# A change to a kernel

A Trainium2 kernel in raw Bass. Each change is traced through the code before it is run; then its result is given, and at the end why.

## The inputs

From the reference program:

~~~python
kernel_name = 'mk_adj_resnorm_d1_adj_r2_04494c'
_drawn_inputs = setup_inputs
def setup_inputs(seed: int=0):
    np.random.seed(seed)
    _w = jnp.asarray
    def _rec_inputs():
        import jax
        import jax.numpy as jnp
        _gk = jax.random.key(seed)
        x = -0.001003 + 1 * jax.random.normal(jax.random.fold_in(_gk, 1), (4096, 128), jnp.float32)
        _a = jax.random.bernoulli(jax.random.fold_in(_gk, 2), 0.00390625, (4096, 4096))
        adj = _a.astype(jnp.int32)
        return (x, adj)
    x, adj = _rec_inputs()
    def _L0_gnn_setup():
        import jax, jax.numpy as jnp
        import numpy as np
        IN_FEATURES = 128
        OUT_FEATURES = 128
        N_HEADS = 4
        N_HIDDEN = OUT_FEATURES // N_HEADS
        N_NODES = 3072
        SLOPE = 0.01
        MASK_VAL = -9000000000000000.0
        key = jax.random.key(seed)
        k1, k2, k3, k4 = jax.random.split(key, 4)
        h = jax.random.normal(k1, (N_NODES, IN_FEATURES), dtype=jnp.float32)
        adj_mat = jax.random.randint(k2, (N_NODES, N_NODES), 0, 2, dtype=jnp.int32)
        W = jax.random.normal(k3, (IN_FEATURES, N_HIDDEN * N_HEADS), dtype=jnp.float32) * (1.414 * np.sqrt(2.0 / (IN_FEATURES + N_HIDDEN * N_HEADS)))
        a = jax.random.normal(k4, (N_HEADS, 2 * N_HIDDEN, 1), dtype=jnp.float32) * (1.414 * np.sqrt(2.0 / (2 * N_HIDDEN + 1)))
        return {'h': h, 'adj_mat': adj_mat, 'W': W, 'a': a}
    _L0_gnn_all = _L0_gnn_setup()
    _L0_gnn_in = {k: v for k, v in _L0_gnn_all.items() if k in ('W', 'a')}
    del _L0_gnn_all
    return {'x': x, 'adj': adj, 'L0_gnn_W': _L0_gnn_in['W'], 'L0_gnn_a': _L0_gnn_in['a']}
def setup_inputs(seed=0):
    import zlib
    import numpy as np
    out = dict(_drawn_inputs(seed))
    spreads = {}
    factors = {}
    for name, (base, spread) in spreads.items():
        noise = np.random.default_rng([zlib.crc32(name.encode()), seed]).standard_normal(out[name].shape)
        drawn = base * np.exp(spread * noise) if base else spread * noise
        out[name] = jnp.asarray(drawn.astype(out[name].dtype))
    for name, factor in factors.items():
        out[name] = (out[name] * factor).astype(out[name].dtype)
    return out
~~~

## The kernel

This version passes the check below. Parts that the changes do not touch are left out, as marked.

~~~python
import concourse.bass as bass
from concourse import mybir
from contextlib import ExitStack
def graph_attention_residual_norm(
    nc: bass.Bass,
    x: bass.AP,
    adj: bass.AP,
    W: bass.AP,
    a: bass.AP,
    score_rows: bass.AP,
    out: bass.AP,
):
# ... lines 13 to 16 left out
    u32 = mybir.dt.uint32
    u8 = mybir.dt.uint8
    ALU = mybir.AluOpType
    ACT = mybir.ActivationFunctionType
    AX = mybir.AxisListType
    N, F = x.shape
    H = a.shape[0]
    D = F // H
    K = D + 1
    PARTS = 3
    KP = PARTS * K
    P = 128
    R = 2
    B = N // (P * R)
    T = B * R
    GT = 4
    GB = GT // R
    G = T // GT
    CH = 1024
    NCH = N // CH
    NT = CH // P
    HB = B // 2
    HALF = N // 2
    STEPS = 2 * NT
    GROUPS = H * G
    ALLG = NCH * GROUPS
    ACC = 6
    PER = 2
    BANK = 512
    NB_ACC = NT // PER
    READS = NB_ACC // 2
# ... lines 48 to 70 stand in the diff
        return bool(BY_MATMUL[g % len(BY_MATMUL)])
    def act_stores(k):
        return k < STEPS or k % STEPS in ACT_STORES
    def stores_before(k, by_act):
        return sum(act_stores(i) == by_act for i in range(k))
    act_before = [0]
    dve_before = [0]
    j_groups = [g for g in range(ALLG) if not j_by_matmul(g)]
    j_before = [0]
    for g in range(ALLG):
        act_before.append(act_before[-1] + GT - dve_tiles(g))
        dve_before.append(dve_before[-1] + dve_tiles(g))
        j_before.append(j_before[-1] + (not j_by_matmul(g)))
    def bank_of(s, j):
        return ((s % H) * NB_ACC + j) % ACC
    def reads_before(s, j):
        had = [(s0, j0) for s0 in range(s) for j0 in range(NB_ACC) if bank_of(s0, j0) == bank_of(s, j)]
        return had[-1][0] * READS + had[-1][1] // 2 + 1 if had else None
    ctx = ExitStack()
    with ctx:
        def sb(name, shape, dt):
            return ctx.enter_context(nc.sbuf_tensor(name, shape, dt))
        def pb(name, shape, dt):
            return ctx.enter_context(nc.psum_tensor(name, shape, dt))
        def sem(name):
            return ctx.enter_context(nc.semaphore(name))
        adj_rows = sb("adj_rows", [P, 2, HALF], i32)
        edge_rows = sb("edge_rows", [P, 2, HALF], fp8)
        edges = sb("edges", [P, 2, G, GB * CH * R], u8)
        above = sb("above", [P, CSLOTS, GB * CH * R], u8)
        ij = sb("ij", [P, ISLOTS + JSLOTS, GB * CH * R], u8)
        imat, jmat = ij[:, 0:ISLOTS, :], ij[:, ISLOTS:, :]
        weights = sb("weights", [P, T + 1, H, 2 * KP], bf16)
        srow = sb("srow", [P, 2, CH], fp32)
        heads = sb("heads", [P, NT, H, K], fp32)
        joined = sb("joined", [P, NT, 2, K], fp32)
        y = sb("y", [P, NT, F], fp32)
        rden = sb("rden", [P, NT, H], fp32)
        stats = sb("stats", [P, NT, 6], fp32)
        moments = sb("moments", [P, NT, 2], fp32)
        rstd = sb("rstd", [P, NT], fp32)
        power = sb("power", [P, NT], fp32)
        ident = sb("ident", [P, P], fp32)
        ident16 = sb("ident16", [P, P], bf16)
        ones = sb("ones", [P, P], bf16)
        onesf = sb("onesf", [H, P], fp32)
        wraw = sb("wraw", [P, F], fp32)
        avec = sb("avec", [P, H, 2, D], fp32)
        wprod = sb("wprod", [P, H, 2, D], fp32)
        wa = sb("wa", [P, 2, H], fp32)
        wx = sb("wx", [P, H * K + H], fp32)
        xsum = sb("xsum", [P, XSUMS], fp32)
        t = sb("t", [P, T, H], fp32)
        tneg = sb("tneg", [P, T, H], fp32)
        tbig = sb("tbig", [P, T, H], fp32)
        eA = sb("eA", [P, T, H], fp32)
        eB = sb("eB", [P, T, H], fp32)
        ab = sb("ab", [P, T, H, 2], fp32)
        tmax = sb("tmax", [P, H], fp32)
        tcol = sb("tcol", [H, 1], fp32)
        tdiag = sb("tdiag", [H, H], fp32)
# ... lines 132 to 155 stand in the diff
        def columns(i, j):
            first = (i // R) * CH * R + i % R
            if j is None:
                return slice(first, first + CH * R - R + 1, R)
            return slice(first + j * P * R, first + (j + 1) * P * R - R + 1, R)
        def start_bank(u):
# ... lines 162 to 177 stand in the diff
        wx_ready = sem("wx_ready")
# ... lines 179 to 184 stand in the diff
        a_residual1, a_residual2 = sem("a_residual1"), sem("a_residual2")
        b_product = sem("b_product")
        b_residual1, b_residual2 = sem("b_residual1"), sem("b_residual2")
        b_high = sem("b_high")
        a_middle, b_middle = sem("a_middle"), sem("b_middle")
        a_split, b_split = sem("a_split"), sem("b_split")
        mean_split = sem("mean_split")
        rows_converted = sem("rows_converted")
        words_turned = sem("words_turned")
        stored_act, stored_dve = sem("stored_act"), sem("stored_dve")
        act_above, dve_above = sem("act_above"), sem("dve_above")
        i_ready, j_ready = sem("i_ready"), sem("j_ready")
        group_summed = sem("group_summed")
        sums_read = sem("sums_read")
# ... lines 199 to 212 stand in the diff
        x_tiles = x.rearrange("(b q r) f -> q b (r f)", q=P, r=R)
        x_rows = x.rearrange("(c b q r) f -> c q b r f", c=NCH, q=P, r=R)
        out_rows = out.rearrange("(c b q r) f -> c q b r f", c=NCH, q=P, r=R)
        y_rows = y[:, :, :].rearrange("p (b r) f -> p b r f", r=R)
# ... lines 217 to 230 stand in the diff
                c, h = s // H, s % H
                if s >= 2:
                    sp.wait_ge(act_above, act_before[(s - 1) * G])
# ... lines 234 to 258 stand in the diff
                    sp.wait_ge(y_out, 16 * c)
                    sp.dma_start(y_rows, x_rows[c]).then_inc(y_in, 16)
            sp.wait_ge(y_normed, NCH)
            sp.dma_start(out_rows[NCH - 1], y_rows).then_inc(y_out, 16)
            sp.wait_ge(y_out, 16 * NCH)
        @block.gpsimd
        def _(pool):
            made = [0]
            def link(ins):
                made[0] += 1
                ins.then_inc(pool_chain, 1)
                pool.wait_ge(pool_chain, made[0])
            link(pool.memset(ident[:, :], 0.0))
            pool.affine_select(out=ident[:, :], in_=ident[:, :], compare_op=ALU.not_equal, fill=1.0,
                               base=0, pattern=[[-1, P]], channel_multiplier=1).then_inc(ident_ready, 1)
            pool.wait_ge(ident_ready, 1)
            link(pool.tensor_copy(ident16[:, :], ident[:, :]))
            link(pool.memset(ones[:, :], 1.0))
            link(pool.memset(power[:, :], -0.5))
            link(pool.memset(meanw[:, :, :], 0.0))
# ... lines 279 to 295 stand in the diff
                pool.tensor_tensor(rstd[:, :], rstd[:, :], power[:, :], ALU.pow).then_inc(rstd_ready, 1)
        @block.scalar
        def _(act):
# ... lines 299 to 307 stand in the diff
                         ).then_inc(stored_act, 1)
            for k in range(N // BANK):
                act.wait_ge(start_filled, U_XT + k + 1)
# ... lines 311 to 364 stand in the diff
            def link(ins):
                made[0] += 1
                ins.then_inc(dve_chain, 1)
                dve.wait_ge(dve_chain, made[0])
            def convert(k):
                dve.wait_ge(adj_in[k % 2], 16 * (k // 2 + 1))
                if k >= 2:
                    dve.wait_ge(words_turned, k - 1)
                nc.vector.tensor_scalar(edge_rows[:, k % 2, :], adj_rows[:, k % 2, :], 0.0, EDGE,
                                        ALU.is_gt, ALU.mult, saturate=False).then_inc(rows_converted, 1)
            def store_edges(k):
# ... lines 376 to 383 stand in the diff
                                      ).then_inc(stored_dve, 1)
            dve.wait_ge(w_in, 16)
            dve.wait_ge(a_in, 16)
            w3 = wraw[:, :].rearrange("p (h d) -> p h d", h=H)
            link(nc.vector.tensor_tensor(wprod[:, :, :, :], w3.unsqueeze(2).broadcast_to([P, H, 2, D]),
                                         avec[:, :, :, :], ALU.mult))
            link(nc.vector.tensor_reduce(wa[:, :, :].rearrange("p k h -> p h k"), wprod[:, :, :, :], AX.X, ALU.add))
            by_head = wx[:, 0:H * K].rearrange("p (h k) -> p h k", h=H)
# ... lines 392 to 400 stand in the diff
            nc.vector.memset(h1[:, :, :, D], 1.0)
            dve.wait_ge(consts_ready, 1)
            dve.wait_ge(start_filled, U_MEAN + 1)
            link(nc.vector.tensor_scalar(meanw[0:XSUMS, :, :].rearrange("p h k -> p (h k)"),
                                         start_bank(U_MEAN)[0:XSUMS, 0:H * K], TINY, None,
                                         ALU.mult))
            link(nc.vector.memset(meanw[0:XSUMS, :, D], TINY * (N // XSUMS)))
            dve.wait_ge(start_filled, U_TMAX + 1)
            link(nc.vector.tensor_reduce(tcol[:, :], start_bank(U_TMAX)[0:H, 0:P], AX.X, ALU.max))
            nc.vector.tensor_scalar(tdiag[:, :], ident[0:H, 0:H], tcol[:, :], None,
                                    ALU.mult).then_inc(tdiag_ready, 1)
            dve.sem_inc(start_read_dve, 2)
            nc.vector.tensor_scalar(tneg[:, :, :], t[:, :, :], -1.0, None, ALU.mult)
            nc.vector.tensor_scalar(tbig[:, :, :], t[:, :, :], BIG, None, ALU.mult).then_inc(t_ready, 1)
            both = weights[:, T, :, :].rearrange("p h (z c k) -> p h z c k", z=2, k=K)
            for part in range(PARTS):
                link(nc.vector.tensor_copy(both[:, :, :, part, :], meanw[:, :, :].unsqueeze(2).broadcast_to([P, H, 2, K])))
# ... lines 418 to 424 stand in the diff
            for to in (eA, eB):
# ... lines 426 to 481 stand in the diff
                                               above[:, g % CSLOTS, :].bitcast(u32), I_SHIFT,
                                               edges[:, c % 2, b, :].bitcast(u32), ALU.logical_shift_left,
                                               ALU.bitwise_and).then_inc(i_ready, 1)
            def make_j(g):
                c, b = g // GROUPS, g % G
                n = j_before[g]
                dve.wait_ge(i_ready, g + 1)
                if n >= JSLOTS:
                    dve.wait_ge(group_summed, j_groups[n - JSLOTS] + 1)
                nc.vector.tensor_tensor(jmat[:, n % JSLOTS, :].bitcast(u32), imat[:, g % ISLOTS, :].bitcast(u32),
                                        edges[:, c % 2, b, :].bitcast(u32), ALU.bitwise_xor).then_inc(j_ready, 1)
            def join(s):
                c, h = s // H, s % H
                dve.wait_ge(group_summed, (s + 1) * G)
                for i in range(READS):
                    first = bank_of(s, 2 * i)
                    view = acc[:, first:first + 2, :, :].rearrange("p b j (z c k) -> p (b j) z k c", z=2, k=K)
                    nc.vector.tensor_reduce(joined[:, i * NT // READS:(i + 1) * NT // READS, :, :], view, AX.X,
                                            ALU.add).then_inc(sums_read, 1)
                dve.wait_ge(sums_read, (s + 1) * READS)
                if s == 0:
                    dve.wait_ge(exp_done, 3)
                rows = ab[:, c * NT:(c + 1) * NT, h, :]
                link(nc.vector.tensor_tensor(joined[:, :, :, :], joined[:, :, :, :],
                                             rows.unsqueeze(3).broadcast_to([P, NT, 2, K]), ALU.mult))
                link(nc.vector.tensor_tensor(heads[:, :, h, :], joined[:, :, 0, :], joined[:, :, 1, :], ALU.add))
            def finish(c, part):
                if part == 0:
                    link(nc.vector.reciprocal(rden[:, :, :], heads[:, :, :, D]))
                    link(nc.vector.tensor_tensor(heads[:, :, :, 0:D], heads[:, :, :, 0:D],
                                                 rden[:, :, :].unsqueeze(3).broadcast_to([P, NT, H, D]), ALU.mult))
                    dve.wait_ge(y_in, 16 * (c + 1))
                    y4 = y[:, :, :].rearrange("p j (h d) -> p j h d", h=H)
                    link(nc.vector.tensor_tensor(y4, y4, heads[:, :, :, 0:D], ALU.add))
                    for j in range(NT):
                        last = nc.vector.bn_stats(stats[:, j, :], y[:, j, :])
                    link(last)
                    for j in range(NT):
                        last = nc.vector.bn_aggr(moments[:, j, :], stats[:, j, :])
                    last.then_inc(moments_ready, 1)
                else:
                    dve.wait_ge(rstd_ready, c + 1)
                    for j in range(NT):
                        last = nc.vector.tensor_scalar(y[:, j, :], y[:, j, :], moments[:, j, 0:1], rstd[:, j:j + 1],
                                                       ALU.subtract, ALU.mult)
                    last.then_inc(y_normed, 1)
            compare(0)
            for g in range(ALLG):
                c, gc, b, s = g // GROUPS, g % GROUPS, g % G, g // G
# ... lines 531 to 541 stand in the diff
                    make_j(g)
                if c and gc in FINISH_AT:
                    finish(c - 1, FINISH_AT.index(gc))
            join(NCH * H - 1)
            finish(NCH - 1, 0)
            finish(NCH - 1, 1)
        @block.tensor
        def _(pe):
            def turn_words(k):
                pe.wait_ge(rows_converted, k + 1)
                if k >= 2:
                    was_stored(pe, k - 2)
                for b in range(HB):
                    last = nc.tensor.transpose(tr[k % 2][:, b * P:(b + 1) * P],
                                               edge_rows[:, k % 2, b * P * R:(b + 1) * P * R].bitcast(bf16),
                                               ident16[:, :])
                last.then_inc(words_turned, 1)
            def free_bank(u):
                if u >= ACC:
# ... lines 561 to 568 stand in the diff
                last.then_inc(start_filled, 1)
# ... lines 570 to 578 stand in the diff
                    k = 2 * p + z
# ... lines 580 to 585 stand in the diff
            pe.wait_ge(tmax_ready, 1)
            nc.tensor.transpose(to[0:H, 0:P], tmax[:, :], ident[:, :]).then_inc(start_filled, 1)
# ... lines 588 to 608 stand in the diff
                    pe.wait_ge(a_split, h + 1)
                    pe.wait_ge(b_split, h + 1)
                pe.wait_ge(i_ready, g + 1)
                if not j_by_matmul(g):
                    pe.wait_ge(j_ready, j_before[g + 1])
                for j in range(NT):
                    bank = bank_of(s, j // PER)
                    if b == 0 and j % PER == 0:
                        had = reads_before(s, j // PER)
                        if had:
                            pe.wait_ge(sums_read, had)
                        nc.tensor.matmul(acc[:, bank, :, :], ones[:, :],
                                         weights[:, T, h, :].unsqueeze(1).broadcast_to([P, PER, 2 * KP]),
                                         start=True, stop=False, skip_group_check=True)
                    to = acc[:, bank, j % PER, :]
                    for i in range(GT):
                        k = b * GT + i
                        cols = columns(i, j)
                        i_m = imat[:, g % ISLOTS, cols].bitcast(fp8)
                        if j_by_matmul(g):
                            nc.tensor.matmul(to, i_m, weights[:, k, h, :], start=False, stop=False,
                                             skip_group_check=True)
                            j_m = edges[:, c % 2, b, cols].bitcast(fp8)
                        else:
                            nc.tensor.matmul(to[:, 0:KP], i_m, weights[:, k, h, 0:KP], start=False, stop=False,
                                             skip_group_check=True)
                            j_m = jmat[:, j_before[g] % JSLOTS, cols].bitcast(fp8)
                        last = nc.tensor.matmul(to[:, KP:2 * KP], j_m, weights[:, k, h, KP:2 * KP], start=False,
                                                stop=(b == G - 1 and i == GT - 1), skip_group_check=True)
                last.then_inc(group_summed, 1)
def kernel(x, adj, L0_gnn_W, L0_gnn_a):
# ... lines 640 to 648 left out
    rows, features = arrays["x"].shape
    score_rows = nc.dram_tensor("score_rows", (heads, rows), mybir.dt.float32, kind="Internal").ap()
    out = nc.dram_tensor("out", (rows, features), mybir.dt.float32, kind="ExternalOutput").ap()
    graph_attention_residual_norm(nc, *args, score_rows, out)
    r = run_bass_kernel_spmd(nc, [arrays], core_ids=[0])
    return r.results[0]["out"]
~~~

## The check

Each version is built for the chip and then run in the instruction-level simulator with its race detector on. The run must end, and the outputs must be finite and agree with the reference within bounds. A version can fail by a data race, a semaphore race, a deadlock, NaN or inf, wrong values, a read of memory that it has not written, or a refusal by the build. The simulator fills memory that was never written with NaN and refuses most reads of bytes that still belong to an earlier tile.

## Change 1, to the kernel above

~~~diff
--- before.py
+++ after.py
@@ -48,23 +48,42 @@
     DVE_TILES = (1, 1, 1, 1, 0)
     BY_MATMUL = (0, 0, 1)
     ACT_STORES = tuple(range(0, STEPS, 2))
-    CONVERT_SPAN = GROUPS - 8
+    CONVERT_FROM, CONVERT_SPAN = 0, GROUPS - 6
+    CONVERT_FROM_0, CONVERT_SPAN_0 = 10, GROUPS - 10
     DVE_STORE_LAG, ACT_STORE_LAG = 4, 6
     JOIN_AT = 2
     FINISH_AT = (4, 6)
     X_AT = 10
-    S4_AFTER = 8
-    CONVERT_FIRST = 5
+    SROW_AFTER = 6
+    FIRST_CONVERT = (0, 0, 1, 1, 2, 2, 3, 3)
+    FIRST_TURN = (0, 0, 1, 1, 2, 2, 3, 3)
+    FIRST_STORE = (2, 2, 3, 3, 4, 4, 5, 5)
+    SPLIT_AT = (None, 1, 4, 7)
+    SPLIT_DVE_LAG, SPLIT_ACT_LAGS = 2, (5, 7, 8)
     BIG = float(2 ** 60)
     TINY = float(2.0 ** -100)
     EPS = 1e-5
     CSLOTS, ISLOTS, JSLOTS = 4, 3, 3
     EDGE, I_SHIFT = -0.125, 5
     XSUMS = N // BANK
-    CONVERT_AT = [i * CONVERT_SPAN // (STEPS - 1) for i in range(STEPS)]
-    TURN_AT = [at + 1 for at in CONVERT_AT]
-    STORE_AT = [at + (ACT_STORE_LAG if i in ACT_STORES else DVE_STORE_LAG) for i, at in enumerate(CONVERT_AT)]
-    LATE_STORES = {0: (12, 13), 1: (14,), 2: (15,)}
+    HALF_STEPS = NT
+    PROJ_CONVERT = {2: 1, 8: 2, 13: 3}
+    PROJ_TURN = {4: 0, 9: 1, 14: 2}
+    PROJ_STORE = {7: 0, 12: 1}
+    EARLY = HALF_STEPS
+    convert_at, turn_at, store_at = {}, {}, {}
+    for k in range(EARLY, STEPS):
+        i = k - EARLY
+        convert_at.setdefault(FIRST_CONVERT[i], []).append(k)
+        turn_at.setdefault(FIRST_TURN[i], []).append(k)
+        store_at.setdefault(FIRST_STORE[i], []).append(k)
+    for k in range(STEPS, NCH * STEPS):
+        c, i = k // STEPS, k % STEPS
+        start, span = (CONVERT_FROM_0, CONVERT_SPAN_0) if c == 1 else (CONVERT_FROM, CONVERT_SPAN)
+        at = (c - 1) * GROUPS + start + i * span // (STEPS - 1)
+        convert_at.setdefault(at, []).append(k)
+        turn_at.setdefault(at + 1, []).append(k)
+        store_at.setdefault(at + (ACT_STORE_LAG if i in ACT_STORES else DVE_STORE_LAG), []).append(k)
     def dve_tiles(g):
         return DVE_TILES[g % len(DVE_TILES)]
     def j_by_matmul(g):
@@ -132,24 +151,22 @@
         tall = sb("tall", [P, H], fp32)
         meanw = sb("meanw", [P, H, K], fp32)
         split = sb("split", [P, T * K], fp32)
-        ij32 = ij[:, :, :].rearrange("p s c -> p (s c)").bitcast(fp32)
+        s_all = sb("s_all", [P, H, T], fp32)
+        s_turned = sb("s_turned", [H * T, P], fp32)
+        early = edges[:, 1, :, :].rearrange("p g c -> p (g c)").bitcast(fp32)
         WIDE = H * K + H
-        features = ij32[:, 0:T * WIDE].rearrange("p (t c) -> p t c", t=T)
+        features = early[:, 0:T * WIDE].rearrange("p (t c) -> p t c", t=T)
         h1 = features[:, :, 0:H * K].rearrange("p t (h k) -> p t h k", h=H)
-        s_rows = features[:, :, H * K:]
-        late_above = above[:, CSLOTS - 3:, :].rearrange("p s c -> p (s c)").bitcast(fp32)[:, 0:2 * T * K].rearrange(
-            "p (z c) -> p z c", z=2)
+        unsplit = [early[:, T * WIDE + i * T * K:T * WIDE + (i + 1) * T * K] for i in range(3)] + [split[:, :]]
+        xq = above[:, :, :].rearrange("p s c -> p (s c)").bitcast(fp32)[:, 0:T * F].rearrange(
+            "p (b r f) -> p b r f", b=B, r=R)
+        xT = ij[:, :, :].rearrange("p s c -> p (s c)").bitcast(fp32)[:, 0:T * F]
         def split_a(h):
-            return late_above[:, h % 2, :].rearrange("p (t k) -> p t k", k=K)
+            return unsplit[h % 2].rearrange("p (t k) -> p t k", k=K)
         def split_b(h):
-            at = (split[:, :], ij32[:, T * WIDE:T * WIDE + T * K])[h % 2]
-            return at.rearrange("p (t k) -> p t k", k=K)
+            return unsplit[2 + h % 2].rearrange("p (t k) -> p t k", k=K)
         def part_of(h, side, part):
             return weights[:, 0:T, h, side * KP + part * K:side * KP + (part + 1) * K]
-        early = edges[:, 1, :, :].rearrange("p g c -> p (g c)").bitcast(fp32)
-        xq = early[:, 0:T * F].rearrange("p (b r f) -> p b r f", b=B, r=R)
-        xT = early[:, T * F:2 * T * F]
-        s4 = early[0:H, 0:N]
         acc_all = pb("acc_all", [P, ACC, PER, BANK // PER], fp32)
         acc = acc_all[:, :, :, 0:2 * KP]
         tr = [pb(f"tr{i}", [P, 2 * BANK], bf16) for i in range(2)]
@@ -162,16 +179,17 @@
             return acc_all[:, u % ACC, :, :].rearrange("p j c -> p (j c)")
         U_XT = 0
         U_PROJ = U_XT + N // BANK
-        U_MEAN = U_PROJ + T // 2
+        U_S = U_PROJ + T // 2
+        U_MEAN = U_S + 1
         U_TMAX = U_MEAN + 1
         U_TALL = U_TMAX + 1
-        U_S4 = U_TALL + 1
-        U_ALL = U_S4 + N // BANK
-        VECTOR_READS = (U_MEAN, U_TMAX, U_TALL)
-        x_in, w_in, a_in, y_in = sem("x_in"), sem("w_in"), sem("a_in"), sem("y_in")
+        U_ALL = U_TALL + 1
+        VECTOR_READS = tuple(range(U_PROJ + 1, U_S, 2)) + (U_MEAN, U_TMAX, U_TALL)
+        x_in = [sem(f"x_in{i}") for i in range(2)]
+        w_in, a_in, y_in = sem("w_in"), sem("a_in"), sem("y_in")
         adj_in = [sem(f"adj_in{i}") for i in range(2)]
         srow_in = [sem(f"srow_in{i}") for i in range(2)]
-        s4_out, y_out = sem("s4_out"), sem("y_out")
+        s_out, y_out = sem("s_out"), sem("y_out")
         ident_ready, consts_ready = sem("ident_ready"), sem("consts_ready")
         pool_chain = sem("pool_chain")
         dve_chain = sem("dve_chain")
@@ -179,6 +197,7 @@
         start_filled = sem("start_filled")
         start_read_act = sem("start_read_act")
         start_read_dve = sem("start_read_dve")
+        s_ready = sem("s_ready")
         tmax_ready, tdiag_ready = sem("tmax_ready"), sem("tdiag_ready")
         t_ready = sem("t_ready")
         exp_in, exp_done = sem("exp_in"), sem("exp_done")
@@ -199,14 +218,19 @@
         rden_ready, added = sem("rden_ready"), sem("added")
         moments_ready, rstd_ready, y_normed = sem("moments_ready"), sem("rstd_ready"), sem("y_normed")
         def store_place(k):
-            c, n, half = k // STEPS, k // 2 % NT, k % 2
+            c, n, half = k // STEPS, k % NT, k // NT % 2
             blocks = edges[:, c % 2, :, :].rearrange("p g (b x) -> p (g b) x", b=GB)
             return blocks[:, half * HB:(half + 1) * HB, n * P * R:(n + 1) * P * R]
         def start_was_read(eng, u):
+            by_dve = sum(v <= u for v in VECTOR_READS)
             if u in VECTOR_READS:
-                eng.wait_ge(start_read_dve, sum(v <= u for v in VECTOR_READS))
+                eng.wait_ge(start_read_dve, by_dve)
             else:
-                eng.wait_ge(start_read_act, u + 1 - sum(v < u for v in VECTOR_READS))
+                eng.wait_ge(start_read_act, u + 1 - by_dve)
+        def heads_are_split(eng):
+            eng.wait_ge(exp_in, 2)
+            eng.wait_ge(a_split, H)
+            eng.wait_ge(b_split, H)
         def was_stored(eng, k):
             eng.wait_ge(stored_act if act_stores(k) else stored_dve, stores_before(k + 1, act_stores(k)))
         block = ctx.enter_context(nc.Block())
@@ -217,14 +241,16 @@
         adj_tiles = adj.rearrange("(b q r) m -> b r q m", q=P, r=R)
         @block.sync
         def _(sp):
-            sp.dma_start(xq.rearrange("p b r f -> p b (r f)"), x_tiles).then_inc(x_in, 16)
+            for i in range(2):
+                sp.dma_start(xq[:, i * HB:(i + 1) * HB, :, :].rearrange("p b r f -> p b (r f)"),
+                             x_tiles[:, i * HB:(i + 1) * HB, :]).then_inc(x_in[i], 16)
             sp.dma_start(wraw[:, :], W).then_inc(w_in, 16)
             sp.dma_start(avec[:, :, :, :].rearrange("p h k d -> p (h k d)"),
                          a.rearrange("h e o -> (h e o)").partition_broadcast(P)).then_inc(a_in, 16)
             def load_adj(k):
                 if k >= 2:
                     sp.wait_ge(rows_converted, k - 1)
-                n, half = k // 2, k % 2
+                n, half = k // STEPS * NT + k % NT, k // NT % 2
                 sp.dma_start(adj_rows[:, k % 2, :],
                              adj_tiles[n // R, n % R, :, half * HALF:(half + 1) * HALF]).then_inc(adj_in[k % 2], 16)
             def load_srow(s):
@@ -234,25 +260,21 @@
                     sp.wait_ge(dve_above, dve_before[(s - 1) * G])
                 sp.dma_start(srow[:, s % 2, :],
                              score_rows[h, c * CH:(c + 1) * CH].partition_broadcast(P)).then_inc(srow_in[s % 2], 16)
-            for k in range(S4_AFTER):
+            for k in range(SROW_AFTER):
                 load_adj(k)
-            start_was_read(sp, U_ALL - 1)
-            sp.dma_start(score_rows, s4).then_inc(s4_out, 16)
-            load_adj(S4_AFTER)
-            sp.wait_ge(s4_out, 16)
+            sp.wait_ge(s_out, 16)
             load_srow(0)
             load_srow(1)
+            for k in range(SROW_AFTER, EARLY + 2):
+                load_adj(k)
             sp.dma_start(y_rows, x_rows[0]).then_inc(y_in, 16)
-            for k in range(S4_AFTER + 1, STEPS + 2):
-                load_adj(k)
             for g in range(ALLG):
                 c, gc, s = g // GROUPS, g % GROUPS, g // G
                 if g % G == 0 and s >= 1 and s + 1 < NCH * H:
                     load_srow(s + 1)
-                for i in range(STEPS):
-                    k = (c + 1) * STEPS + i + 2
-                    if CONVERT_AT[i] == gc and k < NCH * STEPS:
-                        load_adj(k)
+                for k in convert_at.get(g, ()):
+                    if k + 2 < NCH * STEPS:
+                        load_adj(k + 2)
                 if gc == X_AT and c:
                     sp.wait_ge(y_normed, c)
                     sp.dma_start(out_rows[c - 1], y_rows).then_inc(y_out, 16)
@@ -279,17 +301,15 @@
             pool.memset(onesf[:, :], 1.0).then_inc(consts_ready, 1)
             pool.wait_ge(exp_done, 2)
             link(pool.tensor_scalar(eB[:, :, :], eB[:, :, :], -1.0, 0.0, ALU.mult, ALU.add))
-            for pair in range(0, H, 2):
-                for h in (pair, pair + 1):
-                    if h >= 2:
-                        pool.wait_ge(b_split, h - 1)
-                    pool.tensor_tensor(split_b(h), h1[:, :, h, :],
-                                       eB[:, :, h:h + 1].broadcast_to([P, T, K]), ALU.mult).then_inc(b_product, 1)
+            for h in range(H):
+                if h >= 2:
+                    pool.wait_ge(b_split, h - 1)
+                pool.tensor_tensor(split_b(h), h1[:, :, h, :],
+                                   eB[:, :, h:h + 1].broadcast_to([P, T, K]), ALU.mult).then_inc(b_product, 1)
                 for part in range(2):
-                    for h in (pair, pair + 1):
-                        pool.wait_ge((b_high, b_middle)[part], h + 1)
-                        pool.tensor_tensor(split_b(h), split_b(h), part_of(h, 1, part),
-                                           ALU.subtract).then_inc((b_residual1, b_residual2)[part], 1)
+                    pool.wait_ge((b_high, b_middle)[part], h + 1)
+                    pool.tensor_tensor(split_b(h), split_b(h), part_of(h, 1, part),
+                                       ALU.subtract).then_inc((b_residual1, b_residual2)[part], 1)
             for c in range(NCH):
                 pool.wait_ge(moments_ready, c + 1)
                 link(pool.tensor_scalar(rstd[:, :], moments[:, :, 1], 1.0, EPS, ALU.mult, ALU.add))
@@ -299,9 +319,8 @@
             def store_edges(k):
                 act.wait_ge(words_turned, k + 1)
                 c = k // STEPS
-                if k == STEPS + min(ACT_STORES, default=0):
-                    act.wait_ge(start_filled, U_ALL)
-                    act.wait_ge(s4_out, 16)
+                if c == 1:
+                    heads_are_split(act)
                 if c >= 2:
                     act.wait_ge(group_summed, (c - 1) * GROUPS)
                 act.copy(store_place(k).bitcast(fp32), tr[k % 2][:, :].bitcast(fp32).rearrange("p (b n) -> p b n", b=HB)
@@ -311,54 +330,53 @@
                 nc.scalar.activation(xT[:, k * BANK:(k + 1) * BANK], start_bank(U_XT + k), ACT.Identity,
                                      accum_out=xsum[:, k:k + 1]).then_inc(start_read_act, 1)
             for p in range(T // 2):
-                if p % 8 == 0:
-                    store_edges(p // 4)
-                    store_edges(p // 4 + 1)
-                act.wait_ge(start_filled, U_PROJ + p + 1)
-                act.copy(features[:, 2 * p:2 * p + 2, :].rearrange("p t c -> p (t c)"),
-                         start_bank(U_PROJ + p)[:, 0:2 * WIDE]).then_inc(start_read_act, 1)
+                if p % 2 == 0:
+                    act.wait_ge(start_filled, U_PROJ + p + 1)
+                    act.copy(features[:, 2 * p:2 * p + 2, :].rearrange("p t c -> p (t c)"),
+                             start_bank(U_PROJ + p)[:, 0:2 * WIDE]).then_inc(start_read_act, 1)
+                if p in PROJ_STORE:
+                    store_edges(PROJ_STORE[p])
+            act.wait_ge(start_filled, U_S + 1)
+            act.copy(s_turned[:, :], start_bank(U_S)[:, 0:P]).then_inc(start_read_act, 1)
+            start_was_read(act, U_S)
+            act.dma_start(score_rows.rearrange("h (t q) -> (h t) q", q=P), s_turned[:, :]).then_inc(s_out, 16)
+            for k in range(len(PROJ_STORE), 4):
+                store_edges(k)
             act.wait_ge(exp_in, 1)
             nc.scalar.activation(eA[:, :, :], eA[:, :, :], ACT.Exp).then_inc(exp_done, 1)
             nc.scalar.activation(eB[:, :, :], eB[:, :, :], ACT.Exp, scale=0.01).then_inc(exp_done, 1)
-            for k in range(N // BANK):
-                act.wait_ge(start_filled, U_S4 + k + 1)
-                act.copy(s4[:, k * BANK:(k + 1) * BANK], start_bank(U_S4 + k)[0:H, :]).then_inc(start_read_act, 1)
-                if k % 4 == 3:
-                    store_edges(4 + k // 2 - 1)
-                    store_edges(4 + k // 2)
-            early_stores = list(range(8, min(LATE_STORES[0])))
-            for pair in range(0, H, 2):
-                for part in range(PARTS):
-                    for h in (pair, pair + 1):
-                        if part:
-                            act.wait_ge((a_residual1, a_residual2)[part - 1], h + 1)
-                            act.copy(part_of(h, 0, part), split_a(h)).then_inc((a_middle, a_split)[part - 1], 1)
-                        act.wait_ge((b_product, b_residual1, b_residual2)[part], h + 1)
-                        act.copy(part_of(h, 1, part), split_b(h)).then_inc((b_high, b_middle, b_split)[part], 1)
-                    if early_stores and part == 1:
-                        store_edges(early_stores.pop(0))
-                if pair == 0:
-                    act.wait_ge(exp_in, 2)
-                    nc.scalar.activation(ab[:, :, :, :], ab[:, :, :, :], ACT.Exp).then_inc(exp_done, 1)
-            for k in early_stores:
-                store_edges(k)
+            act.wait_ge(exp_in, 2)
+            nc.scalar.activation(ab[:, :, :, :], ab[:, :, :, :], ACT.Exp).then_inc(exp_done, 1)
+            def split_head(h, part):
+                act.wait_ge((b_product, b_residual1, b_residual2)[part], h + 1)
+                act.copy(part_of(h, 1, part), split_b(h)).then_inc((b_high, b_middle, b_split)[part], 1)
+                if part < PARTS - 1:
+                    act.wait_ge((a_residual1, a_residual2)[part], h + 1)
+                    act.copy(part_of(h, 0, part + 1), split_a(h)).then_inc((a_middle, a_split)[part], 1)
+            store_edges(4)
+            split_head(0, 0)
+            store_edges(5)
+            split_head(0, 1)
+            store_edges(6)
+            split_head(0, 2)
+            store_edges(7)
             act.wait_ge(t_ready, 1)
             for g in range(ALLG):
                 c, gc, h, b, s = g // GROUPS, g % GROUPS, g // G % H, g % G, g // G
                 if b == 0:
                     act.wait_ge(srow_in[s % 2], 16 * (s // 2 + 1))
-                if g == 1:
-                    act.wait_ge(a_split, H)
                 if g >= CSLOTS:
                     act.wait_ge(i_ready, g - CSLOTS + 1)
                 for i in range(GT - dve_tiles(g)):
                     nc.scalar.activation(above[:, g % CSLOTS, columns(i, None)], srow[:, s % 2, :], ACT.Sigmoid,
                                          bias=tbig[:, b * GT + i, h:h + 1], scale=BIG).then_inc(act_above, 1)
-                for k in LATE_STORES.get(g, ()):
-                    store_edges(k)
-                for i in range(STEPS if c + 1 < NCH else 0):
-                    if STORE_AT[i] == gc and act_stores(STEPS + i):
-                        store_edges((c + 1) * STEPS + i)
+                for k in store_at.get(g, ()):
+                    if act_stores(k):
+                        store_edges(k)
+                for hs in range(1, H):
+                    for part in range(PARTS):
+                        if g == SPLIT_AT[hs] + SPLIT_ACT_LAGS[part]:
+                            split_head(hs, part)
         @block.vector
         def _(dve):
             made = [0]
@@ -376,8 +394,7 @@
                 dve.wait_ge(words_turned, k + 1)
                 c = k // STEPS
                 if c == 1:
-                    dve.wait_ge(start_filled, U_ALL)
-                    dve.wait_ge(s4_out, 16)
+                    heads_are_split(dve)
                 if c >= 2:
                     dve.wait_ge(group_summed, (c - 1) * GROUPS)
                 nc.vector.tensor_copy(store_place(k).bitcast(u32), tr[k % 2][:, :].bitcast(u32).rearrange("p (b n) -> p b n", b=HB)
@@ -392,9 +409,18 @@
             nc.vector.tensor_copy(by_head[:, :, 0:D], w3)
             nc.vector.tensor_copy(by_head[:, :, D], wa[:, 1, :])
             nc.vector.tensor_copy(wx[:, H * K:], wa[:, 0, :]).then_inc(wx_ready, 1)
-            for k in range(CONVERT_FIRST):
-                convert(k)
-            start_was_read(dve, U_MEAN - 1)
+            convert(0)
+            for p in range(T // 2):
+                if p % 2:
+                    dve.wait_ge(start_filled, U_PROJ + p + 1)
+                    nc.vector.tensor_copy(features[:, 2 * p:2 * p + 2, :].rearrange("p t c -> p (t c)"),
+                                          start_bank(U_PROJ + p)[:, 0:2 * WIDE]).then_inc(start_read_dve, 1)
+                if p in PROJ_CONVERT:
+                    convert(PROJ_CONVERT[p])
+            start_was_read(dve, U_S - 1)
+            start_was_read(dve, U_S - 2)
+            nc.vector.tensor_copy(s_all[:, :, :].rearrange("p h t -> p t h"),
+                                  features[:, :, H * K:]).then_inc(s_ready, 1)
             link(nc.vector.tensor_copy(t[:, :, :], h1[:, :, :, D]))
             nc.vector.tensor_reduce(tmax[:, :], t[:, :, :].rearrange("p t h -> p h t"), AX.X,
                                     ALU.max).then_inc(tmax_ready, 1)
@@ -418,7 +444,6 @@
                 if part < PARTS - 1:
                     link(nc.vector.tensor_tensor(meanw[:, :, :], meanw[:, :, :], both[:, :, 0, part, :], ALU.subtract))
             nc.vector.sem_inc(mean_split, 1)
-            convert(CONVERT_FIRST)
             dve.wait_ge(start_filled, U_TALL + 1)
             nc.vector.tensor_copy(tall[:, :], start_bank(U_TALL)[:, 0:H]).then_inc(start_read_dve, 1)
             dve.wait_ge(start_read_dve, len(VECTOR_READS))
@@ -426,56 +451,52 @@
                 last = nc.vector.tensor_tensor(to[:, :, :], t[:, :, :],
                                                tall[:, :].unsqueeze(1).broadcast_to([P, T, H]), ALU.subtract)
             last.then_inc(exp_in, 1)
+            dve.wait_ge(start_filled, U_S + 1)
+            s_th = s_all[:, :, :].rearrange("p h t -> p t h")
+            link(nc.vector.tensor_tensor(s_th, s_th, tall[:, :].unsqueeze(1).broadcast_to([P, T, H]),
+                                         ALU.add))
+            nc.vector.tensor_scalar(ab[:, :, :, 0], s_th, 0.99, 0.0, ALU.mult, ALU.min)
+            nc.vector.tensor_scalar(ab[:, :, :, 1], s_th, -0.99, 0.0, ALU.mult,
+                                    ALU.min).then_inc(exp_in, 1)
             def compare(g):
                 h, b, s = g // G % H, g % G, g // G
                 n = dve_tiles(g)
                 if n and b < 2:
                     dve.wait_ge(srow_in[s % 2], 16 * (s // 2 + 1))
-                if n and g == 1:
-                    dve.wait_ge(a_split, H)
                 if n and g >= CSLOTS:
                     dve.wait_ge(i_ready, g - CSLOTS + 1)
                 for i in range(GT - n, GT):
                     nc.vector.tensor_scalar(above[:, g % CSLOTS, columns(i, None)], srow[:, s % 2, :],
                                             tneg[:, b * GT + i, h:h + 1], None, ALU.is_ge).then_inc(dve_above, 1)
-            dve.wait_ge(exp_done, 1)
-            todo = list(range(CONVERT_FIRST + 1, STEPS))
-            for pair in range(0, H, 2):
-                for h in (pair, pair + 1):
+            def split_head(h, part):
+                if part == 0:
                     if h >= 2:
                         dve.wait_ge(a_split, h - 1)
                     link(nc.vector.tensor_tensor(split_a(h), h1[:, :, h, :],
                                                  eA[:, :, h:h + 1].broadcast_to([P, T, K]), ALU.mult))
                     link(nc.vector.tensor_copy(part_of(h, 0, 0), split_a(h)))
-                    nc.vector.tensor_tensor(split_a(h), split_a(h), part_of(h, 0, 0),
-                                            ALU.subtract).then_inc(a_residual1, 1)
-                convert(todo.pop(0))
-                convert(todo.pop(0))
-                for h in (pair, pair + 1):
+                else:
                     dve.wait_ge(a_middle, h + 1)
-                    nc.vector.tensor_tensor(split_a(h), split_a(h), part_of(h, 0, 1),
-                                            ALU.subtract).then_inc(a_residual2, 1)
-                convert(todo.pop(0))
-                if pair == 0:
-                    convert(todo.pop(0))
-                    link(nc.vector.tensor_tensor(s_rows, s_rows, tall[:, :].unsqueeze(1).broadcast_to([P, T, H]),
-                                                 ALU.add))
-                    nc.vector.tensor_scalar(ab[:, :, :, 0], s_rows, 0.99, 0.0, ALU.mult, ALU.min)
-                    nc.vector.tensor_scalar(ab[:, :, :, 1], s_rows, -0.99, 0.0, ALU.mult,
-                                            ALU.min).then_inc(exp_in, 1)
-            for k in todo:
-                convert(k)
+                nc.vector.tensor_tensor(split_a(h), split_a(h), part_of(h, 0, part),
+                                        ALU.subtract).then_inc((a_residual1, a_residual2)[part], 1)
+            convert(4)
+            dve.wait_ge(exp_done, 1)
+            split_head(0, 0)
+            convert(5)
+            split_head(0, 1)
+            convert(6)
+            convert(7)
             def make_i(g):
                 c, b = g // GROUPS, g % G
                 dve.wait_ge(act_above, act_before[g + 1])
                 dve.wait_ge(dve_above, dve_before[g + 1])
-                if g % GROUPS == 0:
-                    dve.wait_ge(stored_act, stores_before(STEPS * (c + 1), True))
-                    if c and stores_before(STEPS * (c + 1), False):
-                        dve.wait_ge(stored_dve, stores_before(STEPS * (c + 1), False))
+                if g % GROUPS in (0, G // 2):
+                    steps = STEPS * c + (HALF_STEPS if g % GROUPS == 0 else STEPS)
+                    dve.wait_ge(stored_act, stores_before(steps, True))
+                    if stores_before(steps, False):
+                        dve.wait_ge(stored_dve, stores_before(steps, False))
                 if g == 0:
-                    dve.wait_ge(a_split, H)
-                    dve.wait_ge(b_split, H)
+                    dve.wait_ge(start_filled, U_ALL)
                 if g >= ISLOTS:
                     dve.wait_ge(group_summed, g - ISLOTS + 1)
                 nc.vector.scalar_tensor_tensor(imat[:, g % ISLOTS, :].bitcast(u32),
@@ -531,11 +552,15 @@
                 if g + 1 < ALLG:
                     compare(g + 1)
                 make_i(g)
-                for i in range(STEPS if c + 1 < NCH else 0):
-                    if STORE_AT[i] == gc and not act_stores(STEPS + i):
-                        store_edges((c + 1) * STEPS + i)
-                    if CONVERT_AT[i] == gc:
-                        convert((c + 1) * STEPS + i)
+                for k in store_at.get(g, ()):
+                    if not act_stores(k):
+                        store_edges(k)
+                for k in convert_at.get(g, ()):
+                    convert(k)
+                for hs in range(1, H):
+                    for part in range(PARTS - 1):
+                        if g == SPLIT_AT[hs] + part * SPLIT_DVE_LAG:
+                            split_head(hs, part)
                 if b == JOIN_AT and s:
                     join(s - 1)
                 if not j_by_matmul(g):
@@ -561,8 +586,8 @@
                     start_was_read(pe, u - ACC)
                 return start_bank(u)
             pe.wait_ge(ident_ready, 1)
-            pe.wait_ge(x_in, 16)
             for k in range(N // BANK):
+                pe.wait_ge(x_in[2 * k // (N // BANK)], 16)
                 to = free_bank(U_XT + k)
                 for i in range(GT):
                     last = nc.tensor.transpose(to[:, i * P:(i + 1) * P], xq[:, k * GB + i // R, i % R, :], ident[:, :])
@@ -570,9 +595,8 @@
             pe.wait_ge(wx_ready, 1)
             pe.wait_ge(consts_ready, 1)
             for p in range(T // 2):
-                if p % 8 == 0:
-                    turn_words(p // 4)
-                    turn_words(p // 4 + 1)
+                if p in PROJ_TURN:
+                    turn_words(PROJ_TURN[p])
                 to = free_bank(U_PROJ + p)
                 start_was_read(pe, U_XT + p // 2)
                 for z in range(2):
@@ -580,6 +604,10 @@
                     last = nc.tensor.matmul(to[:, z * WIDE:(z + 1) * WIDE], xT[:, k * P:(k + 1) * P], wx[:, :],
                                             start=True, stop=True)
                 last.then_inc(start_filled, 1)
+            to = free_bank(U_S)
+            pe.wait_ge(s_ready, 1)
+            nc.tensor.transpose(to[:, 0:P], s_all[:, :, :].rearrange("p h t -> p (h t)"),
+                                ident[:, :]).then_inc(start_filled, 1)
             nc.tensor.matmul(free_bank(U_MEAN)[0:XSUMS, 0:H * K], xsum[:, :],
                              wx[:, 0:H * K], start=True, stop=True).then_inc(start_filled, 1)
             to = free_bank(U_TMAX)
@@ -588,21 +616,14 @@
             to = free_bank(U_TALL)
             pe.wait_ge(tdiag_ready, 1)
             nc.tensor.matmul(to[:, 0:H], onesf[:, :], tdiag[:, :], start=True, stop=True).then_inc(start_filled, 1)
-            for k in range(N // BANK):
-                nc.tensor.matmul(free_bank(U_S4 + k)[0:H, :], wa[:, 0, :], xT[:, k * BANK:(k + 1) * BANK],
-                                 start=True, stop=True).then_inc(start_filled, 1)
-                if k % 4 == 3:
-                    turn_words(4 + k // 2 - 1)
-                    turn_words(4 + k // 2)
-            for k in range(8, STEPS):
+            for k in range(len(PROJ_TURN), EARLY):
                 turn_words(k)
             for u in range(U_ALL - ACC, U_ALL):
                 start_was_read(pe, u)
             for g in range(ALLG):
                 c, gc, h, b, s = g // GROUPS, g % GROUPS, g // G % H, g % G, g // G
-                for i in range(STEPS if c + 1 < NCH else 0):
-                    if TURN_AT[i] == gc:
-                        turn_words((c + 1) * STEPS + i)
+                for k in turn_at.get(g, ()):
+                    turn_words(k)
                 if b == 0 and c == 0:
                     if h == 0:
                         pe.wait_ge(mean_split, 1)
~~~

### Trace

1. Hunks in order.
 - Schedules: `convert_at`, `turn_at`, `store_at` dictionaries; only chunk 0's first half is prepared early.
 - Tensors: new `s_all`, `s_turned`; `features` and three `unsplit` areas in `edges[:, 1]`, `xq` in `above`, `xT` in `ij`.
 - Start units: `U_S` replaces the eight S4 units; odd projection units are read by DVE; `x_in` becomes two semaphores; `s_out`, `s_ready` are new.
 - `store_place`, `start_was_read`, `heads_are_split`.
 - SP: x in halves, new adjacency order, score rows now written by ACT's queue.
 - Pool: the b split goes head by head.
 - ACT: even projection copies, stores, `split_head`.
 - DVE: odd copies, `s_all`, ab earlier, `split_head`, half-chunk waits in `make_i`.
 - PE: projection turns, `s_all` transpose, `turn_at`.

2. Constants: N=4096, H=4, D=32, K=33, KP=99, T=32, G=8, NT=8, STEPS=16, GROUPS=32, ALLG=128, EARLY=8, WIDE=136.

3. Does SBUF still fit? In bytes per partition: adj_rows 16384, edge_rows 4096, edges 65536, above 16384, ij 24576, weights 52272, srow 8192, heads 4224, joined 2112, y 4096 give 197872. rden, stats, moments, rstd, power add 448; ident, ident16, ones, onesf 1536; wraw, avec, wprod, wa, wx, xsum 3168; t, tneg, tbig, eA, eB 2560; ab 1024; tmax, tcol, tdiag, tall 52; meanw 528; split 4224. That is 211412, and with `s_all` and `s_turned` 212436. The Trainium skill gives about 208 KiB usable, 212992 bytes. It fits by a few hundred bytes, and rounding the few small tensors to 32 bytes costs about 100.

4. Do the aliases fit? `early` has 8192 fp32; features 4352 plus 3 x 1056 is 7520. `xq` needs 4096 of 4096 in `above`; `xT` 4096 of 6144 in `ij`. PSUM stays at 6 + 2 banks.

5. Start units: U_PROJ=8, U_S=24, U_MEAN=25, U_TMAX=26, U_TALL=27, U_ALL=28. VECTOR_READS is 9,11,...,23 and 25,26,27: eleven. For u=22 the ACT wait is 23-7=16, which is 8 xT copies and 8 even projections. For u=24 it is 25-8=17, met by the `s_turned` copy. DVE reaches 8, then 10 by `sem_inc(start_read_dve, 2)`, then 11. The sequencer's increment cannot overtake the odd copies because `start_was_read(dve, U_S - 1)` waited for 8. `free_bank` calls `start_was_read` for unit u-6, so it waits on the right reader; units 25 to 27 wait for 19, 20, 21.

6. Are xq and xT overwritten too early? `compare(0)` follows DVE's wait for `U_TALL + 1`, ACT's first `above` write follows `U_S + 1`, and `make_i(0)` waits `start_filled, U_ALL`. All x transposes and projections precede those counts on PE, whose matmuls complete in order.

7. Score order: transposing `s_all` as (h t) gives row h*32+t and column q; the DRAM view `"h (t q) -> (h t) q"` writes h*4096+t*128+q, the column order of the old `s4`. ACT waits 17 before its DMA, SP waits `s_out` 16 before reading. `s_all` is changed in place only after `dve.wait_ge(start_filled, U_S + 1)`.

8. Projection turns: DVE converts 0 first, 1 at p=2, 2 at p=8 (needs one turn), 3 at p=13. PE turns 0 at p=4, 1 at p=9, 2 at p=14 (needs store 0, ACT p=7). Turn 3 needs store 1, ACT p=12. No cycle. SP's load 5 needs four conversions, the last at p=13, before `s_out`; that is reachable too.

9. Chunk 0's second half: conversions at g=0..3, turns likewise, stores at g=2..5. PE's turn 14 (g=3) needs store 12 (ACT g=4), whose turn was at PE g=2. `make_i(4)` waits for 16 ACT stores; ACT reaches g=5 with only `i_ready` 2. Closed.

10. Head splits: DVE at g=3 waits `a_middle` 2, produced by ACT at g=6, which needs `i_ready` 3 and stores 14, 15. Conversions 14 and 15 come before that wait in DVE's g=3, so PE can turn them. Head 2 part 1 at DVE g=6 needs ACT g=9, with `i_ready` 6: seven exist. Head 3 part 1 at g=9 needs ACT g=12, with `i_ready` 9: ten exist. PE's g=8 needs `b_split` 2, ACT g=9. Pool's head order matches. No cycle.

11. Does chunk 1 overwrite features or `unsplit` early? `heads_are_split` waits `a_split` and `b_split` 4, reached at ACT g=15. The first DVE chunk-1 store, k=17, is at g=11+4=15, and ACT g=15 needs only `i_ready` 12. Closed by those two waits.

12. Chunk 1's schedule by hand: `at = 10 + i*22//15`. For i=0,1,...,15 this is 10, 11, 12, 14, 15, 17, 18, 20, 21, 23, 24, 26, 27, 29, 30, 32. `ACT_STORES` holds the even i. The odd ones go to DVE at `at + 4`: k=17 at 15, 19 at 18, 21 at 21, 23 at 24, 25 at 27, 27 at 30, 29 at 33, 31 at 36.

13. Is k=31 stored before the wait that needs it? `make_i` acts on `g % GROUPS in (0, G // 2)`. At g=32, steps = 16+8 = 24, and `stores_before(24, False)` counts 17,19,21,23: four, all done by g=24. At g=36, 36%32=4, so steps = 32 and `stores_before(32, False)` is 8. DVE then executes `dve.wait_ge(stored_dve, 8)`.

14. The DVE loop body is `compare(g + 1)`, `make_i(g)`, then `for k in store_at.get(g, ())` with `store_edges(k)`. At g=36 the wait inside `make_i(36)` comes before `store_edges(31)` in the same stream. Before it seven DVE stores exist (g=15 to 33). Could a chunk-2 store supply the eighth? k=33 is converted at 32+26//15=33 and stored at 37, later still. Only DVE's `store_edges` increments `stored_dve`. The eighth increment therefore stands behind its own wait.

15. The ACT share at that place: k=30 is stored by ACT at 30+6=36, where ACT needs `i_ready` 33; that would close. Later chunks: k=47 is at 32+26+4=62, before 68, so chunks 2 and 3 are clear of the fault.

16. Weighing: the earlier aliases, counts and waits close, and step 14 is certain on every schedule. DVE should stop at group 36 with `stored_dve` at 7 against 8; PE, ACT and SP then starve behind `i_ready`, and the run would never end. The forecast is a deadlock.

Verdict before the run: it deadlocks (chance of passing: 3 in 100).

### Result

The version deadlocked.

~~~text
DeadlockException: Deadlock detected!
simulate(): machine quiescent with 52 timeline(s) still parked — deadlock:
  core 0 I-141: parked on SemWait { wait: SyncWait { sync_type: semaphore, id: 136, ant_name: Some("rows_converted"), wait_mode: sem_ge_imm, wait_value: Some(34), wait_reg: None }, receive_overhead_ns: 0 }
  core 0 I-1573: parked on SemWait { wait: SyncWait { sync_type: semaphore, id: 137, ant_name: Some("words_turned"), wait_mode: sem_ge_imm, wait_value: Some(32), wait_reg: None }, receive_overhead_ns: 7 }
  core 0 I-286: parked on SemWait { wait: SyncWait { sync_type: semaphore, id: 148, ant_name: Some("moments_ready"), wait_mode: sem_ge_imm, wait_value: Some(1), wait_reg: None }, receive_overhead_ns: 35 }
[cut]
~~~

## Trying a fix

The message shows an earlier stop than step 14's. `rows_converted` 34 is SP's `load_adj(35)`, so `convert(33)` has not finished; `words_turned` 32 is the wait that `convert(33)` makes at DVE g=33. It needs turn 31, which `turn_at` puts at PE g=33. PE is still in g=32: its banks need `sums_read` from `join(3)`, which DVE runs at g=34, behind that conversion. `CONVERT_SPAN_0 = GROUPS - 10` sets this off by converting 31 at g=32. Step 14's wait at g=36 is a second fault of the same line. A repair must turn 31 by g=32 and, while DVE stores it behind `make_i(g)`, store it by g=35. The span supplies both; 21 would make `convert(28)` at g=26 need a turn at g=25, before `join(2)`, so 20 is needed.

~~~diff
--- before.py
+++ after.py
@@ -50,5 +50,5 @@
     ACT_STORES = tuple(range(0, STEPS, 2))
     CONVERT_FROM, CONVERT_SPAN = 0, GROUPS - 6
-    CONVERT_FROM_0, CONVERT_SPAN_0 = 10, GROUPS - 10
+    CONVERT_FROM_0, CONVERT_SPAN_0 = 10, GROUPS - 12
     DVE_STORE_LAG, ACT_STORE_LAG = 4, 6
     JOIN_AT = 2
~~~

Conversion 31 moves to g=30, its turn to g=31 and its store to g=34, ahead of `make_i(36)`; `convert(33)` then finds 32 turns. At the boundaries g=16 and g=24, conversions up to each join need turns no later than 16 and 24. The first chunk-1 stores stay at 15 and 16, after the head splits. Chunks 2 and 3 keep a schedule that closes by the same test. SBUF is unchanged. The remaining risk is a race or wrong values past group 33, not yet exercised. Chance of passing: 86 in 100.

The patched version passed the check.

The run confirms that the span of 20 ends both ring and late store; the patched version was not run on a chip. It cures the fault and adds no wait. It gives up some spread of chunk 1's conversions over the groups. Neither turning 31 by g=32 nor a span of exactly 20 is a must, as the try has it: a `convert(33)` placed behind `join(3)` could wait for the later turn. `turn_at.setdefault(at + 1, [])` is another place for the ring, but the store behind `make_i(36)` would still need mending. No run tested the two faults apart.

## Why change 1 failed

Each engine's stream meets its waits in order, as the code shows, so work that another engine needs may not stand behind a wait which that work must release. Before the change the conversion offsets ended at 24, so a chunk's last turn and store fell inside the preceding chunk's groups, ahead of the next bank wait. The waits cannot be met, so a chip would hang too (not run).

The trace in hindsight. The forecast outcome was right, but by a wrong first cause. Step 14 decided it: its cycle, `dve.wait_ge(stored_dve, 8)` ahead of `store_edges(31)` at group 36, is real in the printed code but never reached. The patched version lacks it, since k=31 is stored at 30 + 4 = 34.

Step 16 is false where it says "DVE should stop at group 36": DVE stops at group 33. Also false there, if it is read of every wait before group 36: "the earlier aliases, counts and waits close", since no step set `join` against the `sums_read` wait. "Step 14 is certain on every schedule" is false too, since no schedule takes DVE to group 36, and so is "PE, ACT and SP then starve behind `i_ready`": PE waits on `sums_read`, and SP most likely on `rows_converted`.

The recounted schedule of step 12 and the seven stores of step 14 hold. The result shows that the run got past the start phase that steps 5 to 8 checked.

To carry over. When work is moved between groups of a software pipeline, follow each engine's waits across the chunk boundary, including unchanged ones such as the accumulator-bank wait on a later `join`, and take the earliest cycle as the forecast cause.
